# A change to a kernel

A Trainium2 kernel in Tile for eight cores. Each change is traced through the code before it is run; then its result is given, and at the end why.

## The inputs

From the reference program:

~~~python
kernel_name = 'mk_prb_d1_jaxref_r8_384e9b'
_drawn_inputs = setup_float32
def setup_float32(seed: int=0):
    np.random.seed(seed)
    _w = jnp.asarray
    def _L0_attn_setup():
        import math
        import jax, jax.numpy as jnp
        import numpy as np
        B, N, D = (4, 512, 128)
        H, M = (16, 64)
        HD = D // H
        EPS = 1e-06
        def favor_features(data, proj):
            hd = data.shape[-1]
            m = proj.shape[0]
            dn = data / math.sqrt(hd)
            norm_sq = 0.5 * jnp.sum(dn * dn, axis=-1, keepdims=True)
            comb = jnp.einsum('bhnd,md->bhnm', dn, proj) - norm_sq
            comb = comb - jnp.max(comb, axis=-1, keepdims=True)
            return jnp.exp(comb) / math.sqrt(m) + EPS
        key = jax.random.key(0)
        ks = jax.random.split(key, 6)
        x = jax.random.normal(ks[0], (B, N, D), dtype=jnp.float32)
        qkv_w = jax.random.normal(ks[1], (3 * D, D), dtype=jnp.float32) * (1.0 / math.sqrt(D))
        qkv_b = jnp.zeros((3 * D,), dtype=jnp.float32)
        proj_w = jax.random.normal(ks[2], (D, D), dtype=jnp.float32) * (1.0 / math.sqrt(D))
        proj_b = jnp.zeros((D,), dtype=jnp.float32)
        pm = jax.random.normal(ks[3], (M, HD), dtype=jnp.float32)
        pm = pm / jnp.linalg.norm(pm, axis=-1, keepdims=True)
        return {'x': x, 'qkv_w': qkv_w, 'qkv_b': qkv_b, 'proj_w': proj_w, 'proj_b': proj_b, 'projection_matrix': pm}
    _L0_attn_in = _L0_attn_setup()
    def _L0_ffn_setup():
        import jax, jax.numpy as jnp
        import numpy as np
        E = 8
        D = 128
        H = 256
        TOP_K = 2
        key = jax.random.key(0)
        k_x, k_g, k_w1, k_w2 = jax.random.split(key, 4)
        B, S = (4, 256)
        inp = {'input': jax.random.normal(k_x, (B, S, D), dtype=jnp.float32), 'Wg': jax.random.normal(k_g, (D, E), dtype=jnp.float32) * 0.02, 'W1': jax.random.normal(k_w1, (E, D, H), dtype=jnp.float32) * 0.02, 'b1': jnp.zeros((E, H), dtype=jnp.float32), 'W2': jax.random.normal(k_w2, (E, H, D), dtype=jnp.float32) * 0.02, 'b2': jnp.zeros((E, D), dtype=jnp.float32)}
        return inp
    _L0_ffn_in = _L0_ffn_setup()
    _d = {'L0_attn_x': _L0_attn_in['x'], 'L0_attn_qkv_w': _L0_attn_in['qkv_w'], 'L0_attn_qkv_b': _L0_attn_in['qkv_b'], 'L0_attn_proj_w': _L0_attn_in['proj_w'], 'L0_attn_proj_b': _L0_attn_in['proj_b'], 'L0_attn_projection_matrix': _L0_attn_in['projection_matrix'], 'L0_ffn_Wg': _L0_ffn_in['Wg'], 'L0_ffn_W1': _L0_ffn_in['W1'], 'L0_ffn_b1': _L0_ffn_in['b1'], 'L0_ffn_W2': _L0_ffn_in['W2'], 'L0_ffn_b2': _L0_ffn_in['b2']}
    _x0 = _d['L0_attn_x']
    _d['L0_attn_x'] = jax.random.normal(jax.random.fold_in(jax.random.key(0), 1), (8, 1024, 128), dtype=_x0.dtype)
    del _x0
    return _d
def setup_float32(seed=0):
    import zlib
    import numpy as np
    out = dict(_drawn_inputs(seed))
    spreads = {'L0_attn_qkv_b': (0.0, 0.1),
     'L0_attn_proj_b': (0.0, 0.1),
     'L0_ffn_b1': (0.0, 0.538),
     'L0_ffn_b2': (0.0, 0.1)}
    factors = {'L0_attn_projection_matrix': 8.0}
    for name, (base, spread) in spreads.items():
        noise = np.random.default_rng([zlib.crc32(name.encode()), seed]).standard_normal(out[name].shape)
        drawn = base * np.exp(spread * noise) if base else spread * noise
        out[name] = jnp.asarray(drawn.astype(out[name].dtype))
    for name, factor in factors.items():
        out[name] = (out[name] * factor).astype(out[name].dtype)
    return out
def setup_inputs():
    return {k: jnp.asarray(v).astype(jnp.bfloat16) for k, v in setup_float32(0).items()}
~~~

## The kernel

This version passes the check below. Lines that stand in the diff are not repeated here, as marked.

~~~python
import math
import ml_dtypes
import numpy as np
from concourse import bass, mybir
from concourse.libnrt import PhysicalAddress, get_dma_mask_from_physical, logical_to_physical_core_id
BF = mybir.dt.bfloat16
F32 = mybir.dt.float32
ALU = mybir.AluOpType
ACT = mybir.ActivationFunctionType
AX = mybir.AxisListType
PSUM = bass.MemoryType.PSUM
T = 8
EPS = 1e-6
LN_EPS = 1e-5
# ... lines 15 to 43 stand in the diff
def input_shard_spec():
# ... lines 45 to 72 stand in the diff
    x_in = ins["L0_attn_x"]
    at, cval = _constants()
    cdram = nc.inline_tensor(cval, name="consts_bf16")
    sdram = nc.dram_tensor("scores_bounce", [64, 128], BF)
    W1, Wg = ins["L0_ffn_W1"], ins["L0_ffn_Wg"]
    with (
        tc.tile_pool(name="const", bufs=1) as cp,
        tc.tile_pool(name="work", bufs=1) as wp,
        tc.tile_pool(name="fpool", bufs=3) as fp,
# ... lines 82 to 104 stand in the diff
            wr = cp.tile([128, 4, 256], BF, name=f"w1raw{i}")
# ... lines 106 to 111 stand in the diff
        nc.sync.dma_start(out=wp_raw[:], in_=ins["L0_attn_proj_w"][:, :])
        w2 = cp.tile([128, 16, 128], BF, name="w2")
        nc.sync.dma_start(out=w2[:], in_=ins["L0_ffn_W2"][:, :, :].rearrange("e (c h) d -> h (e c) d", h=128))
        b2rep = cp.tile([64, 128], BF, name="b2rep")
        nc.sync.dma_start(out=b2rep[:], in_=ins["L0_ffn_b2"][:, :].unsqueeze(0).broadcast_to([T, 8, 128]))
        b2blk = cp.tile([65, T, 128], BF, name="b2blk")
        nc.sync.dma_start(
            out=b2blk[64:65, :, :], in_=ins["L0_attn_proj_b"][:].unsqueeze(0).unsqueeze(0).broadcast_to([1, T, 128])
        )
        ident = cc_("ident")
        def bank(name):
            return psc.tile([128, 512], F32, name=name, tag="sc")
        def long_bank(name):
            if BANKS == 8:
                return bank(name)
            return pskv.tile([128, 512], F32, name=name, tag="kv")
# ... lines 128 to 163 stand in the diff
        )
        nc.gpsimd.tensor_copy(wqs[:, :, 127], bq[:])
# ... lines 166 to 223 stand in the diff
        qT = wp.tile([128, 1024], BF, name="qT")
        w1 = [cp.tile([128, 4, 256], BF, name=f"w1{i}") for i in range(2)]
# ... lines 226 to 232 stand in the diff
        e8 = wp.tile([128, T, 8], F32, name="e8")
        k8 = wp.tile([128, T, 8], F32, name="k8")
        z8 = wp.tile([128, T], F32, name="z8")
        s8 = wp.tile([128, T, 8], BF, name="s8")
        sB = wp.tile([128, T, 8, 128], BF, name="sB")
        vt = wp.tile([128, 4, 144], F32, name="vt")
        vsum = wp.tile([128, 144], BF, name="vsum")
        vs = wp.tile([128, 144], F32, name="vs")
        c8 = wp.tile([128, 144], BF, name="c8")
        cst = wp.tile([128, 144], F32, name="cst")
        qmT = wp.tile([128, T, 128], BF, name="qmT")
        qmTf = qmT[:].rearrange("p t n -> p (t n)")
        Eq = wp.tile([128, 8, 1024], BF, name="Eq")
        hT = wp.tile([128, 16, 1024], BF, name="hT")
        attnT = wp.tile([128, T, 128], BF, name="attnT")
# ... lines 248 to 271 stand in the diff
        def e8_():
            nc.scalar.activation(out=e8[:], in_=d8[:], func=ACT.Exp)
        def k8a():
            nc.vector.tensor_tensor(out=k8[:], in0=lg[:], in1=top[:, :, 1:2].broadcast_to([128, T, 8]), op=ALU.is_ge)
        def R2():
            nc.vector.tensor_tensor(out=k8[:], in0=k8[:], in1=e8[:], op=ALU.mult)
            nc.vector.tensor_reduce(out=z8[:], in_=k8[:], op=ALU.add, axis=AX.X)
            nc.vector.reciprocal(out=z8[:], in_=z8[:])
            nc.vector.tensor_tensor(out=s8[:], in0=k8[:], in1=z8[:].unsqueeze(2).broadcast_to([128, T, 8]), op=ALU.mult)
        def sTt():
            S["sT"] = bank("sT_ps")[:].bitcast(BF)[0:64, 0:128]
            nc.tensor.transpose(S["sT"], s8[:].rearrange("p t e -> p (t e)"), ident)
        def sTc():
            nc.vector.tensor_copy(sT[0:64, :], S["sT"])
            nc.sync.dma_start(out=sdram[:, :], in_=sT[0:64, :])
            sv = sdram[:, :].rearrange("(t e) n -> t e n", e=8)
            for h, w in ((0, 2), (1, 4)):
                for i in range(0, 8, w):
                    s4, es = slice(4 * h, 4 * h + 4), slice(i, i + w)
                    nc.sync.dma_start(out=sB[:, s4, es, :], in_=sv[s4, es, :].unsqueeze(0).broadcast_to([128, 4, w, 128]))
        def w1_(i):
            nc.gpsimd.tensor_tensor(out=w1[i][0:127], in0=w1raw[i][0:127], in1=w1last[i][0:127], op=ALU.subtract)
        def vsum_():
            nc.gpsimd.tensor_tensor(out=vt[:], in0=va[:, 0:4, :], in1=va[:, 4:8, :], op=ALU.add)
            nc.gpsimd.tensor_tensor(out=vt[:, 0:2, :], in0=vt[:, 0:2, :], in1=vt[:, 2:4, :], op=ALU.add)
            nc.gpsimd.tensor_tensor(out=vsum[:], in0=vt[:, 0, :], in1=vt[:, 1, :], op=ALU.add)
        def b2():
            nc.gpsimd.tensor_tensor(
                out=b2blk[0:64, :, :],
                in0=b2rep[:].unsqueeze(1).broadcast_to([64, T, 128]),
                in1=cc_("tmask")[0:64, :].unsqueeze(2).broadcast_to([64, T, 128]),
                op=ALU.mult,
            )
        def xs_(h, e):
            xs[h, e] = wp.tile([128, 4, 128], BF, name=f"xs{h}{e}")
            s4 = slice(4 * h, 4 * h + 4)
            nc.gpsimd.tensor_tensor(out=xs[h, e][:], in0=xT[:, s4, :], in1=sB[:, s4, e, :], op=ALU.mult)
        def v(h):
            B["v", h] = bank("v_ps")
            for t in range(4):
                mm(B["v", h][:, t * 128 : t * 128 + 128], xT[:, 4 * h + t, :], wT[:, 2, :])
        def vc(h):
            nc.scalar.copy(
                vaug[:, 4 * h : 4 * h + 4, :, 0:8].rearrange("p t h u -> p (t h) u"),
                B["v", h][:].rearrange("p (x u) -> p x u", u=8),
            )
        def qp(h):
            B["qp", h] = bank("q_ps")
            mm(B["qp", h][:], wT[:, 0, :], xTf[:, 512 * h : 512 * h + 512])
        def qpc(h):
            nc.scalar.copy(qT[:, 512 * h : 512 * h + 512], B["qp", h][:])
        def wp_():
            S["wp"] = bank("wp_ps")[:].bitcast(BF)[:, 0:128]
            nc.tensor.transpose(S["wp"], wp_raw[:], ident)
        def wpc():
# ... lines 327 to 374 stand in the diff
            for c in range(8):
                mm(B["kv"][:, 18 * c : 18 * c + 18], F[:, t, c, :], vaug[:, t, 2 * c : 2 * c + 2, :].rearrange("p h u -> p (h u)"),
                   start=(t == 0 and c == 0), stop=(t == T - 1))
        def vs_():
            B["vs"] = bank("vs_ps")
            mm(B["vs"][:, 0:144], ones[:], vsum[:])
        def vsc():
            nc.scalar.activation(out=vs[:], in_=B["vs"][:, 0:144], func=ACT.Copy, scale=8.0 * EPS)
        def kvq_():
            for hh in range(2):
                r = slice(64 * hh, 64 * hh + 64)
                v3 = lambda a: a.rearrange("p (c u) -> p c u", u=18)[r, :, 9 * hh : 9 * hh + 9]
                nc.vector.tensor_tensor(out=kvq[r, :, 9 * hh : 9 * hh + 9], in0=v3(B["kv"][:, 0:144]), in1=v3(vs[:]), op=ALU.add)
        def c8_():
            nc.vector.tensor_scalar(
                out=c8[:], in0=kvq[:].rearrange("p c u -> p (c u)"), scalar1=8.0 * EPS, scalar2=None, op0=ALU.mult
            )
        def cs():
            B["cs"] = bank("cs_ps")
            mm(B["cs"][:, 0:144], ones[:], c8[:])
        def csc():
            nc.scalar.copy(cst[:], B["cs"][:, 0:144])
# ... lines 397 to 414 stand in the diff
                nc.tensor.transpose(S["qt", j][:, i, :], qm[:, 2 * j + i, :, :].rearrange("p h d -> p (h d)"), ident)
        def qc(j):
            nc.vector.tensor_copy(qmT[:, 2 * j : 2 * j + 2, :], S["qt", j])
        def qd(g, a):
            gs = slice(512 * g, 512 * g + 512)
            for q in range(4):
                B["e", g, a, q] = bank("ps_e")
            for q in range(4):
                r = slice(32 * q, 32 * q + 32)
                c = 2 * q + a
# ... lines 425 to 431 stand in the diff
            )
        def nd(p):
            w = B["nd", p] = bank("nd")
            for i in range(2):
                ts_ = slice(128 * (2 * p + i), 128 * (2 * p + i) + 128)
                for c in range(8):
                    mm(w[:, 144 * i + 18 * c : 144 * i + 18 * c + 18], Eq[:, c, ts_], kvq[:, c, :], start=(i == 0 and c == 0))
        def ns(p):
            S["ns", p] = sp.tile([128, 2, 16, 9], F32, name="ns")
            nc.vector.tensor_tensor(
                out=S["ns", p][:].rearrange("p i h u -> p i (h u)"), in0=B["nd", p][:, 0:288].rearrange("p (i k) -> p i k", i=2),
                in1=cst[:].unsqueeze(1).broadcast_to([128, 2, 144]), op=ALU.add,
            )
        def rd(p):
            S["rd", p] = sp.tile([128, 2, 16], F32, name="rd")
            nc.vector.reciprocal(out=S["rd", p][:], in_=S["ns", p][:, :, :, 8])
        def at_(p):
            S["at", p] = sp.tile([128, 2, 16, 8], BF, name="at_")
            nc.vector.tensor_tensor(
                out=S["at", p][:], in0=S["ns", p][:, :, :, 0:8], in1=S["rd", p][:].unsqueeze(3).broadcast_to([128, 2, 16, 8]),
                op=ALU.mult,
            )
        def aT(p):
            S["aT", p] = bank("aT")[:].bitcast(BF)[:, 0:256].rearrange("p (i n) -> p i n", i=2)
            for i in range(2):
                nc.tensor.transpose(S["aT", p][:, i, :], S["at", p][:, i, :, :].rearrange("p h u -> p (h u)"), ident)
        def ac(p):
            nc.vector.tensor_copy(attnT[:, 2 * p : 2 * p + 2, :], S["aT", p])
        def cols(g):
            t0, n = GROUPS[g]
            return slice(128 * t0, 128 * t0 + 128 * n)
        def up(g, e, c2):
            t0, n = GROUPS[g]
            h = t0 // 4
            rhs = xTf[:, cols(g)]
            if (h, e) in xs and (g, e) not in UNSCALED and (g, e) not in ON_DVE:
                rhs = xs[h, e][:, t0 - 4 * h : t0 - 4 * h + n, :].rearrange("d t n -> d (t n)")
            B["up", g, e, c2] = bank("hp")
            mm(B["up", g, e, c2][:, 0 : 128 * n], w1[e // 4][:, e % 4, c2 * 128 : c2 * 128 + 128], rhs)
        def re_(g, e, c2):
            t0, n = GROUPS[g]
            src = B["up", g, e, c2][:, 0 : 128 * n]
            dst = hT[:, 2 * e + c2, cols(g)]
            if (g, e) in ON_DVE:
                nc.vector.scalar_tensor_tensor(
                    out=dst.rearrange("h (t n) -> h t n", n=128), in0=src.rearrange("h (t n) -> h t n", n=128), scalar=0.0,
                    in1=sB[:, t0 : t0 + n, e, :], op0=ALU.max, op1=ALU.mult,
                )
            else:
                nc.scalar.activation(out=dst, in_=src, func=ACT.Relu)
        def mu(g, e, c2):
            t0, n = GROUPS[g]
            dst = hT[:, 2 * e + c2, cols(g)].rearrange("h (t n) -> h t n", n=128)
            nc.gpsimd.tensor_tensor(out=dst, in0=dst, in1=sB[:, t0 : t0 + n, e, :], op=ALU.mult)
        acc = {}
        def po(g):
            t0, n = GROUPS[g]
            for i in range(n):
                first = i == 0 or (SPLIT_LAST and g == 1 and i == 2)
                if first:
                    b = long_bank("po") if i == 0 and g < 2 else bank("po")
                    k = 0
                acc[t0 + i] = b[:, 128 * k : 128 * k + 128]
                B["po", t0 + i] = (b, k)
                k += 1
                mm(acc[t0 + i], sT[:], b2blk[:, t0 + i, :], start=first, stop=False)
        def dn(g, e, c2):
            t0, n = GROUPS[g]
            for t in range(t0, t0 + n):
                mm(acc[t], hT[:, 2 * e + c2, 128 * t : 128 * t + 128], w2[:, 2 * e + c2, :], start=False, stop=False)
        def tiles(t0, n):
            b, k = B["po", t0]
            return b[:, 128 * k : 128 * (k + n)].rearrange("p (t d) -> p t d", d=128)
        def y0a_():
            nc.vector.tensor_tensor(out=y0a[:], in0=tiles(0, 4), in1=x[:, 0:4, :], op=ALU.add)
        def pj(g):
            t0, n = GROUPS[g]
            if g == 0:
                B["pj"] = bank("pj")
            for i in range(n):
                dst = B["pj"][:, 128 * i : 128 * i + 128] if g == 0 else acc[t0 + i]
                mm(dst, attnT[:, t0 + i, :], wT[:, 3, :], start=(g == 0 and i == 0))
        def y_(g):
            if g == 0:
                nc.vector.tensor_tensor(
                    out=y[:, 0:4, :], in0=B["pj"][:].rearrange("p (t d) -> p t d", d=128), in1=y0a[:], op=ALU.add
                )
            else:
                t0 = GROUPS[g][0]
                nc.vector.tensor_tensor(out=y[:, t0 : t0 + 2, :], in0=tiles(t0, 2), in1=x[:, t0 : t0 + 2, :], op=ALU.add)
        def rs(g):
            mm(tiles(6, 2).rearrange("p t d -> p (t d)"), ident, x[:, 6:8, :].rearrange("p t d -> p (t d)"), start=False)
# ... lines 524 to 535 stand in the diff
        for name in ORDER.split():
            if name in fixed:
                fixed[name]()
            else:
                key = name.rstrip("0123456789.")
                indexed[key](*[int(i) for i in name[len(key) :].split(".")])
        order.__exit__(None, None, None)
        every = wp.tile([128, 8, T * 128], BF, name="every")
        ov = out[:, :, :].rearrange("r (p t) d -> p r (t d)", t=T)
        with tc.collective(replica_groups=[list(range(8))], shared_outs=[every[:]], sems=len(CHUNKS)) as cc:
            for arm in tc.SwitchCoreId([mybir.EngineType.Pool, mybir.EngineType.SP]):
                rank = arm.logical % 8
                base = arm.logical - rank
                n4 = arm.node_id_4
                me = arm.pa.phys
                dst = logical_to_physical_core_id(base, n4, trn_type="TRN2")
                pa = PhysicalAddress.from_phys(dst)
                if not rank:
                    cc.wait_entry_barrier(synchronizes=[every[:]])
                for k, (t0, n) in enumerate(CHUNKS):
                    fs = slice(t0 * 128, (t0 + n) * 128)
                    if rank:
                        cc.remote_dma(
                            every[:, rank, fs], y[:].rearrange("p t d -> p (t d)")[:, fs], remote_sem=cc.sems[k],
                            pid=pa.pnc, routing_id=pa.rid, dma_engine_mask=get_dma_mask_from_physical(me, dst),
                        )
                    else:
                        total = 0
                        for r in range(1, 8):
                            ph = logical_to_physical_core_id(base + r, n4, trn_type="TRN2")
                            total += bin(get_dma_mask_from_physical(ph, dst)).count("1")
                        cc.wait_inc(cc.sems[k], total, acquire=[every[:, :, fs]])
                        nc.sync.dma_start(out=ov[:, 0, fs], in_=y[:].rearrange("p t d -> p (t d)")[:, fs])
                        nc.sync.dma_start(out=ov[:, 1:8, fs], in_=every[:, 1:8, fs])
~~~

## The check

Each version is built for the chip and then run in the instruction-level simulator with its race detector on. The run must end, and the outputs must be finite and agree with the reference within bounds. A version can fail by a data race, a semaphore race, a deadlock, NaN or inf, wrong values, a read of memory that it has not written, or a refusal by the build. The simulator fills memory that was never written with NaN and refuses most reads of bytes that still belong to an earlier tile. Tile gives a tile its slot at its first write; tiles of one tag take their slots in the order in which the code first writes them, while other ready work may be reordered; a deadlock over slots is found when the kernel is built.

## Change 1, to the kernel above

~~~diff
--- before.py
+++ after.py
@@ -15,29 +15,28 @@
 GROUPS = ((0, 4), (4, 2), (6, 2))
 UNSCALED = ((0, 6), (0, 7))
 ON_DVE = ((1, 6), (1, 7), (2, 6), (2, 7))
-KBURST = (0, 1, 2, 3)
-QSINGLE = ()
 SPLIT_LAST = False
 BANKS = 8
 ORDER = """
-R1 w1a v0 k8a e8 kb3 R2 vc0 kb1 km3.0 b2 km1.1 ka3.0 kx3.0 km1.0 ka1.1 sTt kx1.1 km3.3 ka1.0 qp0 kx1.0 sTc w1b km1.3
-ka3.3 qpc0 km3.1 ka1.3 kx3.3 km1.2 kx1.3 ka3.1 kb0 kx3.1 km3.2 ka1.2 up0.7.0 km0.3 kx1.2 ka3.2 re0.7.0 km0.2 ka0.3 kx3.2
-km0.0 ka0.2 kx0.3 kb2 km0.1 kx0.2 ka0.0 km2.1 v1 kx0.0 ka0.1 km2.0 vc1 ka2.1 kx2.1 km2.3 ka2.0 vsum kx0.1 qb0 km2.2
-kx2.0 kv0 qm0.1 ka2.3 up0.6.1 kx2.3 ka2.2 qm0.0 kv1 re0.6.1 kv2 kv3 qm0.2 kx2.2 xs0.5 qb1 qm0.3 vs kv4 vsc kv5 qm1.1 kv6
-xs0.2 kv7 up0.5.1 qm1.2 qt0 qp1 re0.5.1 up2.7.0 qc0 xs0.1 up0.6.0 kvq qpc1 up0.2.0 qm1.0 up0.2.1 re0.6.0 c8 re0.2.1
-xs0.4 qm1.3 qb3 re0.2.0 up0.1.1 re2.7.0 cs qm3.0 re0.1.1 up0.1.0 xs1.5 up0.4.0 re0.1.0 qm3.3 up0.4.1 qt1 csc po0 qm3.2
-re0.4.0 xs1.4 dn0.5.1 up2.7.1 re0.4.1 qc1 dn0.4.0 re2.7.1 up0.7.1 qm3.1 qd0.0 cst re0.7.1 mu0.7.0 up2.4.0 up1.4.0
-eq0.0.1 dn0.1.1 dn0.2.0 re1.4.0 mu0.7.1 dn0.4.1 eq0.0.2 dn0.7.0 dn0.1.0 eq0.0.3 qd0.1 xs1.1 re2.4.0 eq0.0.0 qt3 up2.6.0
-dn0.7.1 qc3 eq0.1.2 re2.6.0 up1.6.0 up1.7.1 mu0.6.0 dn0.2.1 re1.6.0 eq0.1.1 up1.1.1 up1.1.0 re1.7.1 up1.7.0 eq0.1.3
-up1.5.1 re1.7.0 xs0.3 re1.1.0 dn0.6.0 re1.1.1 qb2 eq0.1.0 up0.5.0 re1.5.1 qm2.1 xs1.3 nd0 re0.5.0 up0.3.0 qm2.0 up0.3.1
-re0.3.0 dn0.5.0 xs1.2 ns0 up2.3.0 nd1 re0.3.1 qm2.2 dn0.3.0 re2.3.0 dn0.3.1 qm2.3 xs0.0 wp up2.2.1 up2.2.0 wpc up1.6.1
-ns1 re2.2.1 up2.5.1 qt2 re2.2.0 up2.1.1 rd0 po2 re2.5.1 dn2.7.1 mu0.6.1 rd1 up0.0.1 re2.1.1 qc2 dn2.5.1 up0.0.0 re1.6.1
-re0.0.1 dn2.1.1 at0 dn2.3.0 qd1.0 re0.0.0 xs1.0 at1 aT1 dn0.6.1 eq1.0.0 ac1 dn2.6.0 dn2.7.0 dn0.0.0 eq1.0.1 dn2.2.1
-dn2.2.0 eq1.0.3 dn0.0.1 qd1.1 eq1.0.2 y0a up2.0.1 up1.0.1 eq1.1.2 po1 dn1.1.1 dn1.6.1 dn1.7.1 eq1.1.0 aT0 dn1.4.0
-dn1.1.0 ac0 eq1.1.1 dn1.5.1 up2.0.0 pj0 eq1.1.3 dn1.6.0 up1.3.1 y0 dn1.7.0 re1.0.1 dn2.4.0 nd2 re1.3.1 re2.0.1 dn1.0.1
-dn1.3.1 ns2 re2.0.0 up1.4.1 dn2.0.1 up1.3.0 re1.4.1 nd3 rd2 re1.3.0 dn1.4.1 at2 up1.2.0 up1.0.0 ns3 up1.2.1 re1.2.0 aT2
-up1.5.0 re1.0.0 dn1.3.0 ac2 dn1.2.0 re1.5.0 rd3 up2.4.1 dn1.0.0 re1.2.1 pj1 dn1.5.0 at3 re2.4.1 up2.3.1 dn1.2.1 up2.5.0
-re2.3.1 dn2.4.1 y1 aT3 re2.5.0 up2.1.0 up2.6.1 ac3 dn2.0.0 re2.1.0 dn2.5.0 re2.6.1 pj2 dn2.3.1 dn2.1.0 dn2.6.1 y2
+w1a qp0 ks0 qpc0 lg km0.1 ks3 v1 R1 ka0.1 w1b vc1 pk1 v0 kx0.1 km3.0 ks1 e8 pkc1 k8a ka3.0 km1.1 vc0 ks5 R2 ka1.1 kx3.0
+vsum kx1.1 ks6 km5.1 sTt sTc ka5.1 km1.0 up0.6.0 kx5.1 km3.1 ka1.0 re0.6.0 up2.6.1 km0.0 b2 ka3.1 kx1.0 km6.0 kx3.1
+ka0.0 ks4 kx0.0 km5.0 up0.7.0 ka6.0 re0.7.0 kv0 km4.0 ka5.0 kx6.0 kv1 km4.1 ka4.0 kx5.0 ks7 km6.1 ka4.1 kx4.0 kx4.1
+km7.0 ks2 ka6.1 km2.1 ka7.0 kx6.1 km7.1 kx7.0 ka2.1 xs0.1 qs3 kx2.1 km2.0 up0.6.1 ka7.1 re0.6.1 qm3.0 xs0.2 ka2.0 kx7.1
+qs2 qm3.1 vs kx2.0 xs0.4 qm2.0 qs0 vsc kv2 kv3 qm0.1 kv4 kv5 mu0.7.0 kv6 qm0.0 kv7 up0.4.0 qm2.1 qs1 re0.4.0 up0.1.0
+xs0.5 up0.2.0 qm1.0 re0.1.0 qt1 up0.2.1 qm1.1 re0.2.0 up2.7.1 wp mu0.6.0 wpc up0.5.0 qc1 re0.2.1 re2.6.1 qt0 up0.7.1 kvq
+re0.5.0 up0.5.1 mu0.6.1 qc0 up0.4.1 re0.7.1 c8 re2.7.1 po0 cs re0.4.1 dn0.1.0 qd0.1 xs1.1 re0.5.1 dn0.6.1 csc eq0.1.2
+dn0.4.0 dn0.4.1 cst eq0.1.3 qd0.0 xs1.3 eq0.1.1 up1.1.0 dn0.6.0 eq0.1.0 up1.6.1 xs0.3 dn0.7.0 re1.1.0 re1.6.1 up0.1.1
+eq0.0.3 qp1 up1.7.1 eq0.0.0 dn0.2.1 xs1.0 re1.7.1 up0.3.0 qpc1 dn0.5.0 up0.3.1 re0.1.1 qs7 xs1.2 dn0.2.0 re0.3.1 qm7.1
+dn0.5.1 dn0.1.1 eq0.0.1 qs4 qm7.0 xs1.4 eq0.0.2 up2.0.1 up1.2.1 dn0.3.1 qm4.0 re2.0.1 up1.2.0 nd0 re1.2.1 qm4.1 re0.3.0
+xs0.0 up1.0.1 nd1 re1.0.1 ns0 up2.2.0 re1.2.0 qs5 ns1 re2.2.0 qs6 mu0.7.1 qm5.0 up2.4.0 up0.0.1 re2.4.0 up0.0.0 re0.0.1
+qm6.0 dn0.3.0 up2.0.0 xs1.5 up2.1.1 re0.0.0 dn0.0.1 qm6.1 dn0.7.1 re2.1.1 dn0.0.0 rd0 re2.0.0 qt3 rd1 up2.1.0 up1.5.0
+qc3 up2.5.0 re2.1.0 po2 qm5.1 dn2.2.0 re1.5.0 dn2.1.1 dn2.4.0 re2.5.0 up2.6.0 y0a up1.1.1 qt2 up2.4.1 re1.1.1 up1.4.1
+up1.3.1 qc2 re2.4.1 dn2.5.0 re2.6.0 up2.3.1 re1.4.1 dn2.0.0 dn2.1.0 at0 re1.3.1 dn2.6.1 qd1.1 re2.3.1 at1 aT1 aT0
+eq1.1.3 dn2.3.1 ac1 dn2.6.0 ac0 dn2.4.1 dn2.0.1 eq1.1.0 dn2.7.1 pj0 eq1.1.2 qd1.0 y0 eq1.1.1 up1.6.0 po1 eq1.0.0 dn1.4.1
+re1.6.0 dn1.7.1 dn1.3.1 eq1.0.3 up1.0.0 dn1.6.0 up1.7.0 dn1.1.1 eq1.0.2 up2.7.0 re1.7.0 up1.5.1 dn1.2.1 re2.7.0 dn1.5.0
+eq1.0.1 dn1.7.0 up2.2.1 dn1.2.0 re1.5.1 dn2.7.0 nd2 re2.2.1 re1.0.0 nd3 ns2 dn1.5.1 dn2.2.1 ns3 dn1.0.0 up1.4.0 up2.3.0
+rd2 up1.3.0 re1.4.0 dn1.0.1 rd3 dn1.1.0 re2.3.0 dn1.6.1 at2 dn1.4.0 re1.3.0 up2.5.1 at3 dn2.3.0 aT2 re2.5.1 dn1.3.0 aT3
+ac2 dn2.5.1 pj1 ac3 pj2 y1 y2
 """
 SC = 1.0 / math.sqrt(8.0)
 CHUNKS = ((0, 4), (4, 2), (6, 2))
@@ -45,28 +44,26 @@
     return {"L0_attn_x": (("core_a", "core_b", "hbm"), None, None)}
 def _constants():
     p = np.arange(128)
-    cols = {}
-    cols["ident"] = np.eye(128)
-    blk = np.zeros((128, 16))
-    blk[p, p // 8] = 1.0
-    cols["pmask"] = blk
-    cols["neg"] = -np.eye(128)
-    ind = np.zeros((128, 2, 128))
+    pmask = np.zeros((128, 16))
+    pmask[p, p // 8] = 1.0
+    tmask = np.zeros((128, 8))
+    tmask[np.arange(64), np.arange(64) // 8] = 1.0
+    ind = np.zeros((128, 512))
     for h in range(16):
-        a = (h % 4) // 2
-        ind[8 * h, a, (h % 2) * 64 : (h % 2) * 64 + 64] = -1.0
-    cols["ind"] = ind.reshape(128, 256)
-    tm = np.zeros((128, 8))
-    tm[np.arange(64), np.arange(64) // 8] = 1.0
-    cols["tmask"] = tm
-    cols["tie"] = np.tile((np.arange(8) * -1e-6)[None, :], (128, 8))
-    at, parts = {}, []
-    n = 0
+        ind[8 * h, (h % 8) * 64 : (h % 8) * 64 + 64] = -1.0
+    cols = {
+        "ident": np.eye(128),
+        "pmask": pmask,
+        "tmask": tmask,
+        "tie": np.tile((np.arange(8) * -1e-6)[None, :], (128, 8)),
+        "neg": -np.eye(128),
+        "ind": ind,
+    }
+    at, n = {}, 0
     for k, v in cols.items():
         at[k] = (n, n + v.shape[1])
         n += v.shape[1]
-        parts.append(v)
-    return at, np.concatenate(parts, 1).astype(ml_dtypes.bfloat16)
+    return at, np.concatenate(list(cols.values()), 1).astype(ml_dtypes.bfloat16)
 def kernel(tc, ins, outs):
     nc = tc.nc
     out = outs[0]
@@ -82,23 +79,25 @@
         tc.tile_pool(name="small", bufs=4) as sp,
         tc.tile_pool(name="ps_sc", bufs=BANKS, space=PSUM) as psc,
     ):
+        pm = cp.tile([64, 8], BF, name="pm")
+        nc.scalar.dma_start(out=pm[:], in_=ins["L0_attn_projection_matrix"][:, :])
+        wq = cp.tile([128, 3, 128], BF, name="wq")
+        nc.scalar.dma_start(out=wq[:], in_=ins["L0_attn_qkv_w"][:, :].rearrange("(c o) d -> o c d", o=128))
+        bq = cp.tile([128, 3], BF, name="bq")
+        nc.scalar.dma_start(out=bq[:], in_=ins["L0_attn_qkv_b"][:].rearrange("(c o) -> o c", o=128))
+        wgraw = cp.tile([128, 2, 8], BF, name="wgraw")
+        nc.scalar.dma_start(out=wgraw[:, 0, :], in_=Wg[:, :])
+        nc.scalar.dma_start(out=wgraw[:, 1, :], in_=Wg[127:128, :].broadcast_to([128, 8]))
         nc.scalar.preload_act_table_set("natural_log_exp_and_others")
         x = wp.tile([128, T, 128], BF, name="x")
         xv = x_in[0, :, :].rearrange("(p t) d -> p t d", t=T)
         for h in range(2):
             nc.sync.dma_start(out=x[:, 4 * h : 4 * h + 4, :], in_=xv[:, 4 * h : 4 * h + 4, :])
-        wq = cp.tile([128, 3, 128], BF, name="wq")
-        nc.sync.dma_start(out=wq[:], in_=ins["L0_attn_qkv_w"][:, :].rearrange("(c o) d -> o c d", o=128))
-        C = cp.tile([128, cval.shape[1]], BF, name="C")
-        nc.sync.dma_start(out=C[:], in_=cdram[:, :])
-        cc_ = lambda k: C[:, at[k][0] : at[k][1]]
-        pm = cp.tile([64, 8], BF, name="pm")
-        nc.sync.dma_start(out=pm[:], in_=ins["L0_attn_projection_matrix"][:, :])
-        bq = cp.tile([128, 3], BF, name="bq")
-        nc.sync.dma_start(out=bq[:], in_=ins["L0_attn_qkv_b"][:].rearrange("(c o) -> o c", o=128))
-        wgraw = cp.tile([128, 2, 8], BF, name="wgraw")
-        nc.sync.dma_start(out=wgraw[:, 0, :], in_=Wg[:, :])
-        nc.sync.dma_start(out=wgraw[:, 1, :], in_=Wg[127:128, :].broadcast_to([128, 8]))
+        first = at["neg"][0]
+        C = cp.tile([128, first], BF, name="C")
+        nc.sync.dma_start(out=C[:], in_=cdram[:, 0:first])
+        D = cp.tile([128, cval.shape[1] - first], BF, name="D")
+        cc_ = lambda k: C[:, at[k][0] : at[k][1]] if at[k][0] < first else D[:, at[k][0] - first : at[k][1] - first]
         w1raw, w1last = [], []
         for i in range(2):
             es = slice(4 * i, 4 * i + 4)
@@ -106,6 +105,8 @@
             nc.sync.dma_start(out=wr[:], in_=W1[es, :, :].rearrange("e d h -> d e h"))
             wl = cp.tile([128, 4, 256], BF, name=f"w1last{i}")
             nc.sync.dma_start(out=wl[:], in_=W1[es, 127:128, :].rearrange("e d h -> d e h").broadcast_to([128, 4, 256]))
+            if i == 0:
+                nc.sync.dma_start(out=D[:], in_=cdram[:, first:])
             w1raw.append(wr)
             w1last.append(wl)
         wp_raw = cp.tile([128, 128], BF, name="wp_raw")
@@ -128,36 +129,64 @@
         ET = mybir.EngineType
         order = tc.manual_schedule(engines={ET.Pool, ET.PE, ET.DVE, ET.Activation})
         order.__enter__()
-        eps_t = cp.tile([128, 1], F32, name="eps_t")
-        nc.gpsimd.memset(eps_t[:], LN_EPS)
+        ones = cp.tile([128, 128], BF, name="ones")
+        nc.vector.memset(ones[:], 1.0)
         xn = wp.tile([128, T, 128], BF, name="xn")
         nc.gpsimd.memset(xn[:, :, 127:128], 1.0)
-        ones = cp.tile([128, 128], BF, name="ones")
-        nc.gpsimd.memset(ones[:], 1.0)
+        qm = cp.tile([128, T, 16, 8], BF, name="qm")
+        nc.vector.memset(qm[:], 0.0)
+        km = cp.tile([128, T, 16, 8], BF, name="km")
+        nc.vector.memset(km[:], 0.0)
+        kvq = cp.tile([128, 8, 18], BF, name="kvq")
+        nc.vector.memset(kvq[:], 0.0)
+        sT = cp.tile([65, 128], BF, name="sT")
+        nc.vector.memset(sT[64:65, :], 1.0)
         vaug = cp.tile([128, T, 16, 9], BF, name="vaug")
         nc.gpsimd.memset(vaug[:, :, :, 8:9], 1.0)
-        sT = cp.tile([65, 128], BF, name="sT")
-        nc.gpsimd.memset(sT[64:65, :], 1.0)
-        kvq = cp.tile([128, 8, 18], BF, name="kvq")
-        nc.gpsimd.memset(kvq[:], 0.0)
-        qm = cp.tile([128, T, 16, 8], BF, name="qm")
-        nc.gpsimd.memset(qm[:], 0.0)
         st = wp.tile([128, T, 6], F32, name="st")
         mv = wp.tile([128, T, 2], F32, name="mv")
         rstd = wp.tile([128, T], F32, name="rstd")
         nmr = wp.tile([128, T], F32, name="nmr")
         xT = wp.tile([128, T, 128], BF, name="xT")
-        def stats_act(h):
+        wT = cp.tile([128, 4, 128], BF, name="wT")
+        pmt = cp.tile([128, 64], BF, name="pmt")
+        pm2 = cp.tile([128, 16, 64], BF, name="pm2")
+        warm = bank("warm")
+        def warm_up(n):
+            for _ in range(n):
+                nc.tensor.matmul(warm[:, 0:128], lhsT=ones[:], rhs=ones[:], start=True, stop=True)
+        def stats(t):
+            nc.vector.bn_stats(out=st[:, t, :], in_=x[:, t, :])
+        def aggr(t):
+            nc.vector.bn_aggr(out=mv[:, t, :], in_=st[:, t, :])
+        def inv(h):
             sl = slice(h * 4, h * 4 + 4)
-            nc.scalar.activation(out=rstd[:, sl], in_=mv[:, sl, 1], func=ACT.Ln, bias=eps_t[:])
-            nc.scalar.activation(out=rstd[:, sl], in_=rstd[:, sl], func=ACT.Exp, scale=-0.5)
-        for t in range(T + 1):
-            if t < T:
-                nc.vector.bn_stats(out=st[:, t, :], in_=x[:, t, :])
-            if t:
-                nc.vector.bn_aggr(out=mv[:, t - 1, :], in_=st[:, t - 1, :])
-            if t in (4, 8):
-                stats_act(t // 4 - 1)
+            nc.gpsimd.tensor_scalar(out=rstd[:, sl], in0=mv[:, sl, 1], scalar1=LN_EPS, scalar2=-0.5, op0=ALU.add, op1=ALU.pow)
+        def shift(h):
+            sl = slice(h * 4, h * 4 + 4)
+            nc.vector.scalar_tensor_tensor(
+                out=nmr[:, sl], in0=mv[:, sl, 0], scalar=-1.0, in1=rstd[:, sl], op0=ALU.mult, op1=ALU.mult
+            )
+        def norm_act(t):
+            nc.scalar.activation(
+                out=xn[:, t, 0:127], in_=x[:, t, 0:127], func=ACT.Identity, scale=rstd[:, t : t + 1], bias=nmr[:, t : t + 1]
+            )
+        def norm(t):
+            nc.vector.tensor_scalar(
+                out=xn[:, t, 0:127], in0=x[:, t, 0:127], scalar1=mv[:, t, 0:1], scalar2=rstd[:, t : t + 1],
+                op0=ALU.subtract, op1=ALU.mult,
+            )
+        def half_transpose(h):
+            xT_ps = bank("xT_ps")[:].bitcast(BF)[:, 0:512].rearrange("p (t n) -> p t n", n=128)
+            for t in range(h * 4, h * 4 + 4):
+                nc.tensor.transpose(xT_ps[:, t % 4, :], xn[:, t, :], ident)
+            return xT_ps
+        warm_up(16)
+        pmr = cp.tile([64, 16, 8], BF, name="pmr")
+        nc.gpsimd.tensor_copy(pmr[:], pm[:].unsqueeze(1).broadcast_to([64, 16, 8]))
+        pm_ps = bank("pm_ps")[:, 0:64]
+        nc.tensor.matmul(pm_ps, lhsT=pmr[:].rearrange("m r d -> m (r d)"), rhs=ident[0:64, 0:64], start=True, stop=True)
+        nc.scalar.copy(pmt[:], pm_ps)
         wqs = cp.tile([128, 3, 128], BF, name="wqs")
         nc.gpsimd.tensor_tensor(
             out=wqs[:, :, 0:127], in0=wq[:, :, 0:127], in1=wq[:, :, 127:128].broadcast_to([128, 3, 127]), op=ALU.subtract
@@ -166,58 +195,46 @@
         wT_ps = bank("wT_ps")[:].bitcast(BF).rearrange("p (c o) -> p c o", o=128)
         for c in range(3):
             nc.tensor.transpose(wT_ps[:, c, :], wqs[:, c, :], ident)
-        wT = cp.tile([128, 4, 128], BF, name="wT")
-        pmr = cp.tile([64, 16, 8], BF, name="pmr")
-        nc.vector.tensor_copy(pmr[:], pm[:].unsqueeze(1).broadcast_to([64, 16, 8]))
-        pm_ps = bank("pm_ps")[:, 0:64]
-        nc.tensor.matmul(pm_ps, lhsT=pmr[:].rearrange("m r d -> m (r d)"), rhs=ident[0:64, 0:64], start=True, stop=True)
-        warm = bank("warm")
-        def warm_up(n):
-            for _ in range(n):
-                nc.tensor.matmul(warm[:, 0:128], lhsT=ones[:], rhs=ones[:], start=True, stop=True)
-        warm_up(8)
+        nc.scalar.copy(wT[:, 0:3, :], wT_ps[:, 0:3, :])
+        warm_up(6)
+        def pm_blocks(f):
+            sl = slice(8 * f, 8 * f + 8)
+            nc.gpsimd.tensor_tensor(
+                out=pm2[:, sl, :],
+                in0=pmt[:].unsqueeze(1).broadcast_to([128, 8, 64]),
+                in1=cc_("pmask")[:, sl].unsqueeze(2).broadcast_to([128, 8, 64]),
+                op=ALU.mult,
+            )
+        stats(0)
+        for t in range(1, 5):
+            stats(t)
+            aggr(t - 1)
+        stats(5)
+        inv(0)
+        pm_blocks(0)
+        aggr(4)
+        shift(0)
+        norm_act(1)
+        for t in (0, 2, 3):
+            norm(t)
+        tp0 = half_transpose(0)
+        stats(6)
+        aggr(5)
+        stats(7)
+        aggr(6)
+        nc.vector.tensor_copy(xT[:, 0:4, :], tp0)
+        aggr(7)
+        inv(1)
+        pm_blocks(1)
         wg = cp.tile([128, 2, 8], BF, name="wg")
         wg32 = cp.tile([128, 8], F32, name="wg32")
         nc.gpsimd.tensor_tensor(out=wg32[:], in0=wgraw[:, 0, :], in1=wgraw[:, 1, :], op=ALU.subtract)
         nc.gpsimd.tensor_copy(wg[:, 0, :], wg32[:])
         nc.gpsimd.tensor_tensor(out=wg[:, 1, :], in0=wg32[:], in1=wg[:, 0, :], op=ALU.subtract)
-        def half_norm(h):
-            sl = slice(h * 4, h * 4 + 4)
-            nc.vector.scalar_tensor_tensor(
-                out=nmr[:, sl], in0=mv[:, sl, 0], scalar=-1.0, in1=rstd[:, sl], op0=ALU.mult, op1=ALU.mult
-            )
-            for t in range(h * 4, h * 4 + 4):
-                if t in (1, 6):
-                    nc.scalar.activation(
-                        out=xn[:, t, 0:127], in_=x[:, t, 0:127], func=ACT.Identity, scale=rstd[:, t : t + 1], bias=nmr[:, t : t + 1]
-                    )
-                else:
-                    nc.vector.tensor_scalar(
-                        out=xn[:, t, 0:127], in0=x[:, t, 0:127], scalar1=rstd[:, t : t + 1], scalar2=nmr[:, t : t + 1],
-                        op0=ALU.mult, op1=ALU.add,
-                    )
-        def half_transpose(h):
-            xT_ps = bank("xT_ps")[:].bitcast(BF)[:, 0:512].rearrange("p (t n) -> p t n", n=128)
-            for t in range(h * 4, h * 4 + 4):
-                nc.tensor.transpose(xT_ps[:, t % 4, :], xn[:, t, :], ident)
-            return xT_ps
-        half_norm(0)
-        pmt = cp.tile([128, 64], BF, name="pmt")
-        tp0 = half_transpose(0)
-        warm_up(4)
-        nc.scalar.copy(wT[:, 0:3, :], wT_ps[:, 0:3, :])
-        half_norm(1)
-        nc.vector.tensor_copy(xT[:, 0:4, :], tp0)
-        nc.vector.tensor_copy(pmt[:], pm_ps)
-        tp1 = half_transpose(1)
-        nc.vector.tensor_copy(xT[:, 4:8, :], tp1)
-        pm2 = cp.tile([128, 16, 64], BF, name="pm2")
-        nc.gpsimd.tensor_tensor(
-            out=pm2[:],
-            in0=pmt[:].unsqueeze(1).broadcast_to([128, 16, 64]),
-            in1=cc_("pmask").unsqueeze(2).broadcast_to([128, 16, 64]),
-            op=ALU.mult,
-        )
+        shift(1)
+        norm_act(6)
+        for t in (4, 5, 7):
+            norm(t)
         pm2f = pm2[:].rearrange("p j m -> p (j m)")
         xTf = xT[:].rearrange("d t n -> d (t n)")
         kT = wp.tile([128, 1024], BF, name="kT")
@@ -226,7 +243,7 @@
         for i in (1, 0):
             nc.sync.dma_start(out=w1[i][127:128, :, :], in_=ins["L0_ffn_b1"][4 * i : 4 * i + 4, :].unsqueeze(0))
         F = wp.tile([128, T, 8, 128], BF, name="F")
-        km = wp.tile([128, T, 16], BF, name="km")
+        kmT = wp.tile([128, T, 128], BF, name="kmT")
         lg = wp.tile([128, T, 8], F32, name="lg")
         top = wp.tile([128, T, 8], F32, name="top")
         d8 = wp.tile([128, T, 8], F32, name="d8")
@@ -248,24 +265,28 @@
         y = wp.tile([128, T, 128], BF, name="y")
         y0a = wp.tile([128, 4, 128], F32, name="y0a")
         xs = {}
-        ind = cc_("ind").rearrange("p (a u) -> p a u", a=2)
+        ind = cc_("ind")
         va = vaug[:].rearrange("p t h u -> p t (h u)")
         B = {}
         S = {}
-        lg_ps = bank("lg_ps")[:, 0:64].rearrange("p (t e) -> p t e", e=8)
-        def project(h):
-            p_ps = bank("p_ps")
-            nc.tensor.matmul(p_ps[:], lhsT=wT[:, 1, :], rhs=xTf[:, 512 * h : 512 * h + 512], start=True, stop=True)
-            nc.scalar.copy(kT[:, 512 * h : 512 * h + 512], p_ps[:])
-        project(0)
-        for t in range(T):
-            nc.tensor.matmul(lg_ps[:, t, :], lhsT=xT[:, t, :], rhs=wg[:, 0, :], start=True, stop=False)
-            nc.tensor.matmul(lg_ps[:, t, :], lhsT=xT[:, t, :], rhs=wg[:, 1, :], start=False, stop=True)
-        project(1)
+        def pk(h):
+            B["pk", h] = bank("p_ps")
+            mm(B["pk", h][:], wT[:, 1, :], xTf[:, 512 * h : 512 * h + 512])
+        def pkc(h):
+            nc.scalar.copy(kT[:, 512 * h : 512 * h + 512], B["pk", h][:])
+        def lg_():
+            S["lg"] = bank("lg_ps")[:, 0:64].rearrange("p (t e) -> p t e", e=8)
+            for t in range(T):
+                nc.tensor.matmul(S["lg"][:, t, :], lhsT=xT[:, t, :], rhs=wg[:, 0, :], start=True, stop=False)
+                nc.tensor.matmul(S["lg"][:, t, :], lhsT=xT[:, t, :], rhs=wg[:, 1, :], start=False, stop=True)
         def mm(out_, lhsT, rhs, start=True, stop=True, **kw):
             nc.tensor.matmul(out_, lhsT=lhsT, rhs=rhs, start=start, stop=stop, skip_group_check=True, **kw)
+        pk(0)
+        pkc(0)
+        tp1 = half_transpose(1)
+        nc.vector.tensor_copy(xT[:, 4:8, :], tp1)
         def R1():
-            nc.vector.tensor_tensor(out=lg[:], in0=lg_ps, in1=cc_("tie").rearrange("p (t e) -> p t e", e=8), op=ALU.add)
+            nc.vector.tensor_tensor(out=lg[:], in0=S["lg"], in1=cc_("tie").rearrange("p (t e) -> p t e", e=8), op=ALU.add)
             for t in range(T):
                 nc.vector.max(out=top[:, t, :], in_=lg[:, t, :])
             nc.vector.tensor_tensor(out=d8[:], in0=lg[:], in1=top[:, :, 0:1].broadcast_to([128, T, 8]), op=ALU.subtract)
@@ -327,48 +348,31 @@
             nc.scalar.copy(wT[:, 3, :], S["wp"])
         def heads(b):
             return b[:].rearrange("p (h m) -> p h m", m=64)
-        def burst(name, src, j):
-            zs = [bank("ps_" + name) for _ in range(4)]
-            for i in range(2):
-                t = 2 * j + i
-                for q in range(4):
-                    r = slice(32 * q, 32 * q + 32)
-                    mm(zs[q][:, 256 * i : 256 * i + 256], src[r, t * 128 : t * 128 + 128], pm2f[r, 256 * q : 256 * q + 256],
-                       start=(i == 0), tile_position=(32 * q, 0), stop=(name == "q" and i == 1))
-            for q in range(4):
-                B[name, j, q] = zs[q]
-        def single(name, src, j, i):
-            t, f = 2 * j + i // 2, i % 2
-            B[name, j, i] = bank("ps_" + name)
-            mm(B[name, j, i][:], src[:, t * 128 : t * 128 + 128], pm2f[:, 512 * f : 512 * f + 512], stop=(name == "q"))
-        def ks(j, i):
-            single("k", kT, j, i)
-        def kb(j):
-            burst("k", kT, j)
-        def kmv(j, i):
-            if j in KBURST:
-                return km[:, 2 * j : 2 * j + 2, 4 * i : 4 * i + 4]
-            return km[:, 2 * j + i // 2, 8 * (i % 2) : 8 * (i % 2) + 8]
-        def km_(j, i):
-            src = heads(B["k", j, i])
-            if j in KBURST:
-                src = src.rearrange("p (a h) m -> p a h m", a=2)
-            nc.vector.tensor_reduce(out=kmv(j, i), in_=src, op=ALU.max, axis=AX.X)
-        def ka(j, i):
-            m = kmv(j, i)
-            if j in KBURST:
-                m = m.unsqueeze(3).broadcast_to([128, 2, 4, 64])
-            else:
-                m = m.unsqueeze(2).broadcast_to([128, 8, 64])
-            mm(B["k", j, i][:], cc_("neg"), m, start=False)
-        def kx(j, i):
-            if j in KBURST:
-                dst = F[:, 2 * j : 2 * j + 2, 2 * i : 2 * i + 2, :].rearrange("p a c u -> p a (c u)")
-                src = B["k", j, i][:].rearrange("p (a n) -> p a n", a=2)
-            else:
-                dst = F[:, 2 * j + i // 2, 4 * (i % 2) : 4 * (i % 2) + 4, :].rearrange("p c u -> p (c u)")
-                src = B["k", j, i][:]
-            nc.scalar.activation(out=dst, in_=src, func=ACT.Exp, scale=SC)
+        def scores(name, src, t):
+            for f in range(2):
+                B[name, t, f] = bank("ps_" + name)
+            for f in range(2):
+                r = slice(64 * f, 64 * f + 64)
+                mm(B[name, t, f][:], src[r, t * 128 : t * 128 + 128], pm2f[r, 512 * f : 512 * f + 512], tile_position=(64 * f, 0),
+                   stop=(name == "q"))
+        def ks(t):
+            scores("k", kT, t)
+        def km_(t, f):
+            nc.vector.tensor_reduce(out=km[:, t, 8 * f : 8 * f + 8, 0], in_=heads(B["k", t, f]), op=ALU.max, axis=AX.X)
+        def ka(t, f):
+            mm(B["k", t, f][:], cc_("neg"), km[:, t, 8 * f : 8 * f + 8, 0].unsqueeze(2).broadcast_to([128, 8, 64]), start=False)
+        def kt(t):
+            S["kt", t] = bank("km_ps")[:].bitcast(BF)[:, 0:128]
+            nc.tensor.transpose(S["kt", t], km[:, t, :, :].rearrange("p h d -> p (h d)"), ident)
+        def kc(t):
+            nc.vector.tensor_copy(kmT[:, t, :], S["kt", t])
+        def kd(t):
+            for f in range(2):
+                r = slice(64 * f, 64 * f + 64)
+                mm(B["k", t, f][:], kmT[r, t, :], ind[r, :], start=False, tile_position=(64 * f, 0))
+        def kx(t, f):
+            dst = F[:, t, 4 * f : 4 * f + 4, :].rearrange("p c u -> p (c u)")
+            nc.scalar.activation(out=dst, in_=B["k", t, f][:], func=ACT.Exp, scale=SC)
         def kv(t):
             if t == 0:
                 B["kv"] = long_bank("kv_ps")
@@ -397,18 +401,10 @@
         def cst_():
             d = cst[:].rearrange("p (h u) -> p h u", u=9)[:, :, 8]
             nc.gpsimd.tensor_scalar(out=d, in0=d, scalar1=64.0 * EPS, scalar2=None, op0=ALU.add)
-        def qs(j, i):
-            single("q", qT, j, i)
-        def qb(j):
-            burst("q", qT, j)
-        def qm_(j, i):
-            src = heads(B["q", j, i])
-            if j in QSINGLE:
-                dst = qm[:, 2 * j + i // 2, 8 * (i % 2) : 8 * (i % 2) + 8, 0]
-            else:
-                dst = qm[:, 2 * j : 2 * j + 2, 4 * i : 4 * i + 4, 0]
-                src = src.rearrange("p (a h) m -> p a h m", a=2)
-            nc.vector.tensor_reduce(out=dst, in_=src, op=ALU.max, axis=AX.X)
+        def qs(t):
+            scores("q", qT, t)
+        def qm_(t, f):
+            nc.vector.tensor_reduce(out=qm[:, t, 8 * f : 8 * f + 8, 0], in_=heads(B["q", t, f]), op=ALU.max, axis=AX.X)
         def qt(j):
             S["qt", j] = bank("qm_ps")[:].bitcast(BF)[:, 0:256].rearrange("p (i n) -> p i n", i=2)
             for i in range(2):
@@ -425,7 +421,7 @@
                 mm(B["e", g, a, q][:], pm2f[r, 128 * c : 128 * c + 128], qT[r, gs], stop=False, tile_position=(32 * q, 0))
             for q in range(4):
                 r = slice(32 * q, 32 * q + 32)
-                mm(B["e", g, a, q][:], ind[r, a, :], qmTf[r, gs], start=False, tile_position=(32 * q, 0))
+                mm(B["e", g, a, q][:], ind[r, 256 * (q % 2) + 128 * a : 256 * (q % 2) + 128 * a + 128], qmTf[r, gs], start=False, tile_position=(32 * q, 0))
         def eq(g, a, q):
             nc.scalar.activation(
                 out=Eq[:, 2 * q + a, 512 * g : 512 * g + 512], in_=B["e", g, a, q][:], func=ACT.Exp, scale=SC
@@ -524,12 +520,12 @@
         def y1b():
             nc.scalar.copy(y[:, 6:8, :], tiles(6, 2))
         fixed = {
-            "R1": R1, "e8": e8_, "k8a": k8a, "R2": R2, "sTt": sTt, "sTc": sTc, "vsum": vsum_, "b2": b2, "wp": wp_, "wpc": wpc,
+            "lg": lg_, "R1": R1, "e8": e8_, "k8a": k8a, "R2": R2, "sTt": sTt, "sTc": sTc, "vsum": vsum_, "b2": b2, "wp": wp_, "wpc": wpc,
             "vs": vs_, "vsc": vsc, "kvq": kvq_, "c8": c8_, "cs": cs, "csc": csc, "cst": cst_, "y0a": y0a_, "y1b": y1b,
             "w1a": lambda: w1_(0), "w1b": lambda: w1_(1),
         }
         indexed = {
-            "v": v, "vc": vc, "qp": qp, "qpc": qpc, "ks": ks, "kb": kb, "km": km_, "ka": ka, "kx": kx, "kv": kv, "qs": qs, "qb": qb,
+            "v": v, "vc": vc, "qp": qp, "qpc": qpc, "pk": pk, "pkc": pkc, "ks": ks, "km": km_, "ka": ka, "kt": kt, "kc": kc, "kd": kd, "kx": kx, "kv": kv, "qs": qs,
             "qm": qm_, "qt": qt, "qc": qc, "qd": qd, "eq": eq, "nd": nd, "ns": ns, "rd": rd, "at": at_, "aT": aT, "ac": ac,
             "xs": xs_, "up": up, "re": re_, "mu": mu, "po": po, "dn": dn, "pj": pj, "y": y_, "rs": rs,
         }
~~~

### Trace

1. The diff, hunk by hunk.
 - `ORDER` is replaced; `KBURST` and `QSINGLE` go. It drives most uses of the eight `sc` banks.
 - `_constants`: columns become ident 0:128, pmask 128:144, tmask 144:152, tie 152:216, neg 216:344, ind 344:856. `ind` has 512 columns.
 - Small loads move to `nc.scalar`; constants split into `C` [128,216] and `D` [128,640].
 - Memsets move between Pool and DVE; `km` becomes [128,8,16,8]. `stats`, `aggr`, `inv`, `shift`, `norm` replace the Ln/Exp statistics. `pm2` is built in halves on Pool.
 - `kmT` is new; projections and logits become `pk`, `pkc`, `lg`.
 - `scores` replaces burst/single, with two 64-row tiles in two banks. `kt`, `kc`, `kd` are defined.
 - `qd` slices `ind` anew; the dictionaries follow.

2. Constants. `first = at["neg"][0]` is 216. Can `cc_` reach the wrong tile? ident, pmask, tmask and tie end at or before 216 and read `C`. neg gives `D[:, 0:128]` and ind gives `D[:, 128:640]`. `po` also assigns `first`, but inside its own function, so the lambda keeps 216. `D` is filled by `cdram[:, first:]`, 640 columns, before any traced reader.

3. Statistics. The loop runs stats 1..4 and aggr 0..3, so `inv(0)` reads written `mv[:,0:4]`. aggr 4, 5, 6, 7 precede `inv(1)`. `inv` computes (var + 1e-5)^-0.5 on Pool, SBUF to SBUF in fp32, with a positive base. Is pow legal on Pool? The Trainium skill does not say; the other operand rules (no PSUM) hold. `norm` computes (x − mean)·rstd with two fp32 pointer scalars, equal dtypes. `norm_act` has bias −mean·rstd, written by `shift(h)` just before it. Tokens 1,0,2,3 and 6,4,5,7 cover all eight tiles, and column 127 comes from the memset.

4. Early PSUM. `ones` is set before `warm_up(16)`. `pm_ps` is copied by ScalarE into `pmt`, so Pool reads only SBUF in `pm_blocks`. The two calls write heads 0:8 and 8:16. `wT_ps` is copied before `pk(0)`. `pk` calls `mm`, whose def stands above `pk(0)`. `tp1` is copied to `xT[:, 4:8, :]` before ORDER starts. Each of these banks gets its last access before ORDER starts.

5. `scores`. For f=0: rows 0:64, columns 0:512, heads 0..7, position (0,0). For f=1: rows 64:128, columns 512:1024, heads 8..15, position (64,0). Partition p is nonzero only for head p//8, so the half contraction is complete. Do two row tiles meet in one bank? The Trainium skill's PSUM page names that as a collision; `B[name, t, f] = bank(...)` gives each its own. The later `ka` uses the full array on the same bank, but reads `km`, which the reduce produced from that bank, so it is ordered after the first matmul.

6. `ka` and `kx`. The moving operand is `km[:, t, 8f:8f+8, 0]` repeated 64 times, [128,8,64]; the result subtracts the token's maximum per head. The first matmul set the bits on all 512 columns, so `start=False` adds. `kx` writes `F[:, t, 4f:4f+4, :]`, the four head pairs, as `kv` reads them. The order km, ka, kx holds for all sixteen: 0.1, 3.0, 1.1, 5.1, 1.0, 3.1, 0.0, 6.0, 5.0, 4.0, 4.1, 6.1, 7.0, 2.1, 7.1, 2.0. kv0 comes after kx0.0; kv1 after kx1.0; kv2 after kx2.0; kv7 after kx7.1.

7. `qd`. Head h = 4q+2a+b has its row at 8h and columns (h%8)·64 = 256(q%2)+128a+64b. The slice begins at `256 * (q % 2) + 128 * a`, so b selects 64-column halves. q=0,a=0: heads 0,1 in 0:128. q=3,a=1: heads 14,15 in 384:512. Other heads of the quadrant are zero in that slice. Correct.

8. Does ORDER ask for a ninth bank before a release that stands later? Live counts: qp0 1, ks0 3, qpc0 2, lg 3, ks3 5, v1 6, R1 5, vc1 4, pk1 5, v0 6, kx0.1 5, ks1 7, pkc1 6, vc0 5, ks5 7, kx3.0 6, kx1.1 5, ks6 7, sTt 8, sTc 7, up0.6.0 8, kx5.1 7, re0.6.0 6, up2.6.1 7, kx1.0 and kx3.1 5, ks4 7, kx0.0 6, up0.7.0 7, re0.7.0 6, kv0 7. Then kx6.0, kx5.0 5, ks7 7, kx4.0, kx4.1 5, ks2 7, kx6.1, kx7.0 5, qs3 7, kx2.1 6, up0.6.1 7. Peak 8, never 9.

9. Middle: after re2.7.1 two are live; po0 3, cs 4, re0.4.1 3, qd0.1 7, re0.5.1 and csc 5, two eq 3, qd0.0 7, eq0.1.1 6, up1.1.0 7, eq0.1.0 6, up1.6.1 7, both re 5, up0.1.1 6, eq0.0.3 5, qp1 6, up1.7.1 7. After eq0.0.0, re1.7.1 and qpc1 with the two up0.3 it is 6, re0.1.1 5, qs7 7. Late: qd1.1 6, re2.3.1 5, aT1 6, aT0 7, then ac1, ac0 and eq down to 3 with pj0, qd1.0 7, y0 and eq1.1.1 5, up1.6.0 6, po1 7. No cycle over slots.

10. Producers in ORDER. ks5 follows pkc1; qs7 follows qpc1. qt1 follows qm2.* and qm3.*, qt0 follows qm1.1, qt3 follows qm6.1, qt2 follows qm5.1. qc0 and qc1 precede qd0.1; qc2 and qc3 precede qd1.1. All eight eq0 precede nd0, all eight eq1 precede nd2. cst precedes ns0.

11. Scaling. `up` tests `xs` when called: xs0.1, 0.2, 0.4, 0.5, 0.3, 0.0 each stand before their first up0, and xs1.0..1.5 before their up1/up2. Are the unscaled (0,6), (0,7) multiplied? mu0.6.0, 0.6.1, 0.7.0, 0.7.1 each follow their re and precede their dn. Each group has sixteen dn, each after its re; dn0 is complete before y0a, and dn1, dn2 before y1, y2. pj1 follows ac2 and pj2 follows ac3.

12. Leftovers. `kt`, `kc`, `kd` are absent from ORDER, so unwritten `kmT` is never read. Growth is about 4 KiB in `km` and `kmT` and 512 bytes of constants. Removed names (`eps_t`, `lg_ps`, `kmv`) have no printed reader. All ORDER names parse: `lg` is fixed, `pkc1` strips to `pkc`.

13. Weighing. No fault was found. The riskiest new access is the 64-row score pair followed by the full-array `ka` add; separate banks from `B[name, t, f] = bank("ps_" + name)` and the `km` dependency close it. The slot count reaches exactly 8 twice without exceeding it. The remaining doubt is pow on Pool. The forecast is a pass.

Verdict before the run: it passes the check (chance of passing: 88 in 100).

### Result

The version was refused by the build.

~~~text
AssertionError: tensor_scalar on nc.gpsimd: op0=add and op1=pow must each be one of bypass, add, subtract, mult, max, min, is_equal, is_gt, is_ge, is_le, is_lt, the Pool engine's TENSOR_SCALAR op set (neuron-cc: NCC_IXCG966 "Instruction engine check failed (Pool)"; a bit-vector op pair is a Vector-engine-only form there, NCC_IBIR766). not_equal and the bit-vector ops run on nc.vector.tensor_scalar; divide, pow, mod and abs_max on neither engine's tensor_scalar
~~~

## Trying a fix

The message names `nc.gpsimd`, `op0=add` and `op1=pow`. Change 1's `inv(h)` issues just that pair to form `rstd` as (variance + `LN_EPS`) to the power -0.5, so building stops at `inv(0)`. Step 3 raised the legality of pow and left it open. `add` is in the listed set and `pow` is not. The message bars `pow` from `nc.vector.tensor_scalar` too, so changing the engine is no cure. A repair must compute the reciprocal root otherwise. The removed ScalarE pair, Ln with bias `eps_t` and Exp with scale -0.5, gives the same value, and the preloaded set is `natural_log_exp_and_others`. It needs `eps_t` back. The other printed `tensor_scalar` calls use mult, add and subtract. The new order of statistics, `shift` and `norm` can stay.

~~~diff
--- before.py
+++ after.py
@@ -132,4 +132,6 @@
         ones = cp.tile([128, 128], BF, name="ones")
         nc.vector.memset(ones[:], 1.0)
+        eps_t = cp.tile([128, 1], F32, name="eps_t")
+        nc.gpsimd.memset(eps_t[:], LN_EPS)
         xn = wp.tile([128, T, 128], BF, name="xn")
         nc.gpsimd.memset(xn[:, :, 127:128], 1.0)
@@ -162,5 +164,6 @@
         def inv(h):
             sl = slice(h * 4, h * 4 + 4)
-            nc.gpsimd.tensor_scalar(out=rstd[:, sl], in0=mv[:, sl, 1], scalar1=LN_EPS, scalar2=-0.5, op0=ALU.add, op1=ALU.pow)
+            nc.scalar.activation(out=rstd[:, sl], in_=mv[:, sl, 1], func=ACT.Ln, bias=eps_t[:])
+            nc.scalar.activation(out=rstd[:, sl], in_=rstd[:, sl], func=ACT.Exp, scale=-0.5)
         def shift(h):
             sl = slice(h * 4, h * 4 + 4)
~~~

No `pow` remains, and both activations ran in the passing kernel. On ScalarE `inv(0)` stands before `norm_act(1)` and waits only for aggr 0 to 3; `inv(1)` waits for aggr 7, whose DVE predecessors need only `tp0`, so no cycle forms. `eps_t` adds 4 bytes of data per partition and no bank. The refusal came before `ORDER` was traced, so a hidden fault in the new bank order or the 64-row score tiles is the main risk. A pass is likely. Chance of passing: 84 in 100.

The patched version passed the check.

The run confirms the cause and a legal form. The patch cures the fault, but gives up computing `rstd` on Pool: ScalarE does it as before change 1. That the ScalarE pair costs no accuracy on a chip is open, as the patched version was not run on one. The forecast's "waits only for aggr 0 to 3" leaves out the `eps_t` memset and the ScalarE copies to `pmt` and `wT` that stand before it, and "need only `tp0`" leaves out `shift(0)`, which reads `rstd` from `inv(0)`.

## Why change 1 failed

An operation is legal for an engine and an instruction form together: `ALU.pow` can be named in the code and still have no place in a `tensor_scalar`. The deciding rule comes from the build's own assertion. Before the change nothing printed used pow: `rstd` came from two ScalarE activations, a form outside that rule.

On a chip. The build refuses this version, so no program exists and nothing reaches a chip.

The trace in hindsight. Step 3 reached the deciding line, asked "Is pow legal on Pool?" and left it unanswered. It passed on with "the other operand rules (no PSUM) hold", which settles the memory but not the operation. Step 13 named the doubt again and ranked it below the score pair, and the forecast stood at 88.

The printed code held a warning. The version before the change computed `rstd` with `ACT.Ln` and `ACT.Exp`, and the other Pool `tensor_scalar` printed, in `cst_`, uses only `ALU.add`. That does not prove the new form illegal, but it marked an open question at which the build could refuse.

Steps 8 and 9, which found no cycle over slots, did not bear on the refusal. The patched version keeps the same `ORDER` and passed, which bears out that finding.

To carry over. When a change moves arithmetic to another engine's `tensor_scalar`, check each of `op0` and `op1` against that engine's operation set; pow is accepted by neither the Pool nor the Vector form, and an unanswered legality question should weigh in the forecast.
